# A change to a kernel

A Trainium2 kernel in Tile. Each change is traced through the code before it is run; then its result is given, and at the end why.

## The inputs

From the reference program:

~~~python
kernel_name = 'mk_adj_preln_d2_adj_256_1b63d0'
def setup_inputs(seed: int = 0):
    np.random.seed(seed)
    _w = jnp.asarray
    def _rec_inputs():
        import jax
        import jax.numpy as jnp
        _gk = jax.random.key(seed)
        x = -0.000929 + 1 * jax.random.normal(jax.random.fold_in(_gk, 1), (16, 1024, 256), jnp.float32)
        _w = (1.0 + jnp.arange(1024, dtype=jnp.float32)) ** -0.5
        _w = _w / _w.mean()
        _pij = jnp.clip(0.03125 * _w[:, None] * _w[None, :], 0.0, 1.0)
        _a = jax.random.uniform(jax.random.fold_in(_gk, 2), (16, 1024, 1024)) < _pij
        adj = _a.astype(jnp.int32)
        return x, adj
    x, adj = _rec_inputs()
    def _L0_gnn_setup():
        import jax, jax.numpy as jnp
        import numpy as np
        B, N, E, H = (2, 2048, 256, 4)
        DK = E // H
        key = jax.random.key(seed)
        ks = jax.random.split(key, 7)
        xav = lambda k, shape, fan_in, fan_out: jax.random.uniform(k, shape, minval=-1.0, maxval=1.0, dtype=jnp.float32) * np.sqrt(6.0 / (fan_in + fan_out))
        return {'node_embeddings': jax.random.normal(ks[0], (B, N, E), dtype=jnp.float32), 'adjacency_matrices': jax.random.randint(ks[1], (B, N, N), 0, 2, dtype=jnp.int32), 'Wq': xav(ks[2], (H, E, DK), E, DK), 'Wk': xav(ks[3], (H, E, DK), E, DK), 'Wv': xav(ks[4], (H, E, DK), E, DK), 'Wo': xav(ks[5], (E, E), E, E), 'bo': jnp.zeros((E,), dtype=jnp.float32)}
    _L0_gnn_all = _L0_gnn_setup()
    _L0_gnn_in = {k: v for k, v in _L0_gnn_all.items() if k in ('Wq', 'Wk', 'Wv', 'Wo', 'bo', )}
    del _L0_gnn_all
    def _L1_gnn_setup():
        import math
        import jax, jax.numpy as jnp
        import numpy as np
        B, N, E, H = (1, 4096, 256, 8)
        D = E // H
        key = jax.random.key(seed)
        ks = jax.random.split(key, 10)
        s = 1.0 / math.sqrt(E)
        return {'x': jax.random.normal(ks[0], (B, N, E), dtype=jnp.float32), 'adjacency': jax.random.randint(ks[1], (B, N, N), 0, 2, dtype=jnp.int32), 'Wq': jax.random.normal(ks[2], (E, E), dtype=jnp.float32) * s, 'bq': jnp.zeros((E,), dtype=jnp.float32), 'Wk': jax.random.normal(ks[3], (E, E), dtype=jnp.float32) * s, 'bk': jnp.zeros((E,), dtype=jnp.float32), 'Wv': jax.random.normal(ks[4], (E, E), dtype=jnp.float32) * s, 'bv': jnp.zeros((E,), dtype=jnp.float32), 'Wo': jax.random.normal(ks[5], (E, E), dtype=jnp.float32) * s, 'bo': jnp.zeros((E,), dtype=jnp.float32)}
    _L1_gnn_all = _L1_gnn_setup()
    _L1_gnn_in = {k: v for k, v in _L1_gnn_all.items() if k in ('Wq', 'bq', 'Wk', 'bk', 'Wv', 'bv', 'Wo', 'bo', )}
    del _L1_gnn_all
    return {
        "x": x,
        "adj": adj,
        "L0_gnn_Wq": _L0_gnn_in["Wq"],
        "L0_gnn_Wk": _L0_gnn_in["Wk"],
        "L0_gnn_Wv": _L0_gnn_in["Wv"],
        "L0_gnn_Wo": _L0_gnn_in["Wo"],
        "L0_gnn_bo": _L0_gnn_in["bo"],
        "L1_gnn_Wq": _L1_gnn_in["Wq"],
        "L1_gnn_bq": _L1_gnn_in["bq"],
        "L1_gnn_Wk": _L1_gnn_in["Wk"],
        "L1_gnn_bk": _L1_gnn_in["bk"],
        "L1_gnn_Wv": _L1_gnn_in["Wv"],
        "L1_gnn_bv": _L1_gnn_in["bv"],
        "L1_gnn_Wo": _L1_gnn_in["Wo"],
        "L1_gnn_bo": _L1_gnn_in["bo"],
    }
~~~

## The kernel

This version passes the check below. Parts that the changes do not touch are left out, as marked.

~~~python
import math
from contextlib import ExitStack
import concourse.bass as bass
import concourse.tile as tile
from concourse import mybir
from concourse.bass import ts
from concourse.masks import make_identity
from concourse._compat import with_exitstack
F32 = mybir.dt.float32
BF16 = mybir.dt.bfloat16
I32 = mybir.dt.int32
F8 = mybir.dt.float8e4
AF = mybir.ActivationFunctionType
ALU = mybir.AluOpType
PSUM = bass.MemoryType.PSUM
P = 128
EPS = 1e-5
HEADS = (4, 8)
LEAD = 2
SUM_MIN, SUM_MAX = 1e-15, 1e15
BIG = 1e20
MASKED = 1e30
MIN_INIT = 1e28
class Weights:
    pass
def load_weights(nc, const, a):
    w = Weights()
    def mat(src, name):
        t = const.tile([P, 2, 256], F32, tag=name, name=name)
        nc.scalar.dma_start(t, src.rearrange("(c p) f -> p c f", p=P))
        return t
    def row(src, name):
        t = const.tile([P, 256], F32, tag=name, name=name)
        nc.scalar.dma_start(t, src.partition_broadcast(P))
        return t
    def col(src, name):
        t = const.tile([P, 2], F32, tag=name, name=name)
        nc.scalar.dma_start(t, src.rearrange("(c p) -> p c", p=P))
        return t
    w.k, w.q, w.v, w.o = [], [], [], []
    for layer in range(2):
        for kind, mats in (("k", w.k), ("q", w.q), ("v", w.v), ("o", w.o)):
            mats.append(mat(a[f"w{kind}{layer}"], f"w{kind}{layer}"))
    w.bo = [row(a["bo0"], "bo0"), row(a["bo1"], "bo1")]
    w.bq = col(a["bq1"], "bq1")
    w.bk = col(a["bk1"], "bk1")
    w.bv = col(a["bv1"], "bv1")
    w.ident = const.tile([P, P], F32, tag="ident", name="ident")
    make_identity(nc, w.ident)
    w.identb = const.tile([P, P], BF16, tag="identb", name="identb")
    make_identity(nc, w.identb)
    w.ones = const.tile([P, 64], F32, tag="ones", name="ones")
    nc.gpsimd.memset(w.ones, 1.0)
    w.mhalf = const.tile([P, 4], F32, tag="mhalf", name="mhalf")
    nc.gpsimd.memset(w.mhalf, -0.5)
    return w
def fast_program(ctx, tc, a, w, chk):
    nc = tc.nc
    x, adj, out = a["x"], a["adj"], a["out"]
# ... lines 60 to 66 stand in the diff
    pp = ctx.enter_context(tc.tile_pool(name="pp", bufs=2))
    small = ctx.enter_context(tc.tile_pool(name="small", bufs=4))
    ps_s = ctx.enter_context(tc.tile_pool(name="ps_s", bufs=3, space=PSUM))
    ps_o = ctx.enter_context(tc.tile_pool(name="ps_o", bufs=1, space=PSUM))
    dram = ctx.enter_context(
        tc.tile_pool(name="dram", bufs=4, space=bass.MemoryType.DRAM)
    )
    nc.vector.memset(chk, 1.0)
# ... lines 75 to 94 stand in the diff
                self.loaded += 1
        def turn(self):
            t = self.turned
            src = self.src.pop(t)
            pt = psum_pair(f"pm_{self.b}_{t}").bitcast(BF16)[:, 0, :].rearrange(
                "p (k q) -> p k q", q=P
            )
            for k in range(NT):
                nc.tensor.transpose(pt[:, k, :], src[:, ts(k, P)], w.identb)
            nc.scalar.activation(
# ... lines 105 to 123 stand in the diff
                self.mv[half] = small.tile([P, 4, 2], F32, tag="mv", name=f"mv_{n}")
            mv = self.mv[half]
            for i in tiles:
# ... lines 127 to 153 stand in the diff
            self.hT[half] = actp.tile([P, 2, 512], F32, tag="hT", name=f"hT_{self.n}_{half}")
            pt = psum_pair(f"ph_{self.n}_{half}")
            for c in range(2):
                for i in range(4):
# ... lines 158 to 163 stand in the diff
                for c in range(2):
                    nc.tensor.matmul(
                        pq[:, m, :], wt[self.layer][:, c, ts(m, P)], self.hT[half][:, c, :],
                        start=(c == 0), stop=(c == 1),
                    )
            to = dst[:, :, ts(half, 512)]
            if self.layer == 0:
                if is_q:
                    nc.vector.tensor_copy(to, pq)
                else:
                    nc.scalar.copy(to, pq)
            else:
                for m in range(2):
                    if is_q:
                        nc.vector.tensor_scalar_add(to[:, m, :], pq[:, m, :], w.bq[:, m : m + 1])
                    else:
                        nc.scalar.activation(
                            to[:, m, :], pq[:, m, :], AF.Identity, bias=w.bk[:, m : m + 1]
                        )
        def k(self, half):
            self.kq(half, False)
        def q(self, half):
            self.kq(half, True)
        def values(self, half):
            pv = psum_pair(f"pv_{self.n}_{half}").rearrange("p a (t e) -> p (a t) e", e=E)
            for i in range(4):
                for c in range(2):
                    nc.tensor.matmul(
                        pv[:, i, :], self.hT[half][:, c, ts(i, P)], w.v[self.layer][:, c, :],
                        start=(c == 0), stop=(c == 1),
                    )
            nc.scalar.copy(self.v[:, ts(half, 4), :], pv)
# ... lines 196 to 209 stand in the diff
                st = Step()
                st.gr, st.j, st.n, st.last = self, j, f"{self.n}_{j}", j == n_j - 1
                yield st
        def count(self, p, start, stop):
            if start:
                self.s = ps_o.tile([P, 512], F32, tag="pz", name=f"pz_{self.n}")
            for r in range(self.per):
                nc.tensor.matmul(
                    self.s[r * self.D : (r + 1) * self.D, :], w.ones[:, : self.D], p[:, r, :],
                    start=start, stop=stop,
                )
        def copy_out(self):
            self.ob = work.tile([P, 512], F32, tag="o", name=f"o_{self.n}")
            nc.scalar.copy(self.ob, self.o)
        def lanes(self, t):
            return t.rearrange("r (c f) -> (r c) f", f=self.n_f)
        def spread(self):
            s = work.tile([P, 512], F32, tag="s", bufs=1, name=f"s_{self.n}")
            nc.scalar.copy(s, self.s)
            sd = dram.tile([self.per, 512], F32, tag=f"sd{self.layer}", name=f"sd_{self.n}")
            nc.sync.dma_start(sd, s.rearrange("(r d) q -> r d q", d=self.D)[:, 0, :])
            self.sn = small.tile([P, self.n_f], F32, tag="sn", name=f"sn_{self.n}")
            nc.sync.dma_start(self.sn, self.lanes(sd))
        def invert(self):
            vn = small.tile([P, self.n_f], F32, tag="vn", name=f"vn_{self.n}")
            nc.vector.reciprocal(vn, self.sn)
            vd = dram.tile([self.per, 512], F32, tag=f"vd{self.layer}", name=f"vd_{self.n}")
            nc.sync.dma_start(self.lanes(vd), vn)
            self.inv = work.tile([P, 512], F32, tag="inv", bufs=1, name=f"inv_{self.n}")
            for r in range(self.per):
                nc.sync.dma_start(
                    self.inv[r * self.D : (r + 1) * self.D, :], vd[r].partition_broadcast(self.D)
                )
        def test(self):
            c = chk[:, : self.n_f]
            for bound, op in ((SUM_MIN, ALU.is_ge), (SUM_MAX, ALU.is_le)):
                ok = small.tile([P, self.n_f], F32, tag="ok", name=f"ok_{self.n}_{op.name}")
# ... lines 247 to 267 stand in the diff
        D = gr.D
        st.ps = [psum_pair(f"ps_{st.n}_{i}") for i in range(2)]
        st.blocks = []
        for i in range(4):
            r, kt = (i, st.j) if gr.layer else (i % 2, 2 * st.j + i // 2)
            st.blocks.append((r, kt))
            nc.tensor.matmul(
                st.ps[i // 2][:, i % 2, :],
                gr.inp.kT[r * D : (r + 1) * D, gr.g, ts(kt, P)],
                gr.inp.qT[r * D : (r + 1) * D, gr.g, ts(gr.qh, 512)],
                start=True, stop=True,
            )
    def exponentials(st, between):
        gr = st.gr
        odd = st.j % 2
        st.p = pp.tile([P, 4, 512], F32, tag=f"p{odd}", bufs=2 if odd else 3, name=f"p_{st.n}")
        for i in range(2):
            half = st.p[:, ts(i, 2), :]
# ... lines 286 to 292 stand in the diff
            if i == 0:
                between()
    def weigh(st):
        gr = st.gr
        D = gr.D
        if st.j == 0:
            gr.o = ps_o.tile([P, 512], F32, tag="po", name=f"po_{gr.n}")
        for i, (r, kt) in enumerate(st.blocks):
            h = gr.g * gr.per + r
            nc.tensor.matmul(
                gr.o[r * D : (r + 1) * D, :], gr.inp.v[:, kt, h * D : (h + 1) * D],
                st.p[:, i, :], start=(kt == 0), stop=(kt == NT - 1),
            )
    def add_tiles(st):
        gr = st.gr
        t = work.tile([P, 2, 512], F32, tag="t", bufs=3, name=f"t_{st.n}")
        engine = nc.vector if st.j else nc.gpsimd
        engine.tensor_add(t, st.p[:, 0:2, :], st.p[:, 2:4, :])
# ... lines 311 to 360 stand in the diff
                    copy()
# ... lines 362 to 434 stand in the diff
        inp.add_bias(half)
    for half in range(QH):
        inp.turn(half)
        inp.k(half)
# ... lines 439 to 446 stand in the diff
            pb, w.bv[:, c : c + 1].to_broadcast([P, P]), w.o[1][:, c, :],
            start=(c == 0), stop=(c == 1),
        )
# ... lines 450 to 505 stand in the diff
    ps = ctx.enter_context(tc.tile_pool(name="vps", bufs=1, space=PSUM))
    row = work.tile([P, 1], F32, tag="row", name="row")
    nc.vector.tensor_reduce(row, chk, mybir.AxisListType.X, ALU.min)
    tot = ps.tile([1, 1], F32, tag="tot", name="tot")
    nc.tensor.matmul(tot, row, w.ones[:, 0:1], start=True, stop=True)
    bad = work.tile([1, 1], I32, tag="bad", name="bad")
    nc.vector.tensor_scalar(bad, tot, -1.0, float(P), op0=ALU.mult, op1=ALU.add)
    return bad
def careful_program(ctx, tc, a, w):
    nc = tc.nc
    x, adj, out = a["x"], a["adj"], a["out"]
    B, N, E = x.shape
    NT = N // P
    actp = ctx.enter_context(tc.tile_pool(name="cact", bufs=1))
    bv = actp.tile([P, E], F32, tag="bv", name="c_bv")
    nc.sync.dma_start(bv, a["bv1"].partition_broadcast(P))
    work = ctx.enter_context(tc.tile_pool(name="cwork", bufs=2))
    small = ctx.enter_context(tc.tile_pool(name="csmall", bufs=4))
    ps_s = ctx.enter_context(tc.tile_pool(name="cps_s", bufs=2, space=PSUM))
    ps_t = ctx.enter_context(tc.tile_pool(name="cps_t", bufs=2, space=PSUM))
    ps_o = ctx.enter_context(tc.tile_pool(name="cps_o", bufs=1, space=PSUM))
    def layer_of(b, layer, xt):
        H = HEADS[layer]
        D = E // H
        per = P // D
        scale = 1.0 / math.sqrt(D)
        hT = actp.tile([P, 2, N], F32, tag="hT", name=f"c_hT_{layer}")
        qT = actp.tile([P, 2, N], F32, tag="qT", name=f"c_qT_{layer}")
        kT = actp.tile([P, 2, N], F32, tag="kT", name=f"c_kT_{layer}")
        v = actp.tile([P, NT, E], F32, tag="v", name=f"c_v_{layer}")
        for t in range(NT):
            n = f"c_{layer}_{t}"
            stats = small.tile([P, nc.vector.BN_STATS_DIM], F32, tag="stats", name=f"st_{n}")
            nc.vector.bn_stats(stats, xt[:, t, :])
            mv = small.tile([P, 2], F32, tag="mv", name=f"mv_{n}")
            nc.vector.bn_aggr(mv, stats)
            ve = small.tile([P, 1], F32, tag="ve", name=f"ve_{n}")
            nc.vector.tensor_scalar_add(ve, mv[:, 1:2], EPS)
            rstd = small.tile([P, 1], F32, tag="rstd", name=f"rstd_{n}")
            nc.gpsimd.tensor_tensor(rstd, ve, w.mhalf[:, 0:1], ALU.pow)
            hn = work.tile([P, E], F32, tag="hn", name=f"hn_{n}")
            nc.vector.tensor_scalar(
                hn, xt[:, t, :], mv[:, 0:1], rstd, op0=ALU.subtract, op1=ALU.mult
            )
            pt = ps_t.tile([P, 2, P], F32, tag="t", name=f"pht_{n}")
            for c in range(2):
                nc.tensor.transpose(pt[:, c, :], hn[:, ts(c, P)], w.ident)
            nc.vector.tensor_scalar_max(hT[:, :, ts(t, P)], pt, 0.0)
        for t in range(NT):
            pv = ps_t.tile([P, E], F32, tag="t", name=f"c_pv_{layer}_{t}")
            for c in range(2):
                nc.tensor.matmul(
                    pv, hT[:, c, ts(t, P)], w.v[layer][:, c, :], start=(c == 0), stop=(c == 1)
                )
            if layer == 0:
                nc.scalar.copy(v[:, t, :], pv)
            else:
                nc.vector.tensor_add(v[:, t, :], pv, bv)
        for half in range(N // 512):
            for m in range(2):
                for wt, dst in ((w.k[layer], kT), (w.q[layer], qT)):
                    is_q = dst is qT
                    pq = ps_t.tile(
                        [P, 512], F32, tag="t", name=f"c_pq_{layer}_{half}_{m}_{int(is_q)}"
                    )
                    for c in range(2):
                        nc.tensor.matmul(
                            pq, wt[:, c, ts(m, P)], hT[:, c, ts(half, 512)],
                            start=(c == 0), stop=(c == 1),
                        )
                    to = dst[:, m, ts(half, 512)]
                    if layer == 0:
                        nc.vector.tensor_scalar_mul(to, pq, -1.0 if is_q else 1.0)
                    elif is_q:
                        nc.vector.tensor_scalar(
                            to, pq, w.bq[:, m : m + 1], -1.0, op0=ALU.add, op1=ALU.mult
                        )
                    else:
                        nc.vector.tensor_scalar_add(to, pq, w.bk[:, m : m + 1])
        for t in range(NT):
            n = f"c_{layer}_{t}"
            ad = work.tile([P, N], I32, tag="ad", name=f"ad_{n}")
            nc.sync.dma_start(ad, adj[b, ts(t, P), :])
            mask = work.tile([P, N], F32, tag="mask", name=f"mask_{n}")
            nc.gpsimd.tensor_scalar(
                mask, ad, 0.0, MASKED,
# ... lines 592 to 596 left out
            for h in range(H):
                c, r0 = h // per, (h % per) * D
                s = ps_s.tile([P, N], F32, tag="s", name=f"ps_{n}_{h}")
                for half in range(N // 512):
                    nc.tensor.matmul(
                        s[:, ts(half, 512)], qT[r0 : r0 + D, c, ts(t, P)],
                        kT[r0 : r0 + D, c, ts(half, 512)], start=True, stop=True,
                    )
                sm = work.tile([P, N], F32, tag="sm", name=f"sm_{n}_{h}")
                nc.vector.tensor_tensor_reduce(
                    out=sm, in0=s, in1=mask, scale=scale, scalar=MIN_INIT,
                    op0=ALU.add, op1=ALU.min, accum_out=low[:, h : h + 1],
                )
                p = work.tile([P, N], F32, tag="p", name=f"p_{n}_{h}")
# ... lines 611 to 614 left out
                for q in range(2):
                    pt = ps_t.tile([P, 4, P], F32, tag="t", name=f"ppt_{n}_{h}_{q}")
                    for k in range(4):
                        nc.tensor.transpose(pt[:, k, :], p[:, ts(4 * q + k, P)], w.ident)
                    sb = work.tile([P, 4, P], F32, tag="pT", name=f"pT_{n}_{h}_{q}")
                    nc.vector.tensor_copy(sb, pt)
                    for k in range(4):
                        kt = 4 * q + k
                        nc.tensor.matmul(
                            o[:, h, :], sb[:, k, :], v[:, kt, h * D : (h + 1) * D],
                            start=(kt == 0), stop=(kt == NT - 1),
                        )
            inv = small.tile([P, H], F32, tag="inv", name=f"inv_{n}")
            nc.vector.reciprocal(inv, tot)
            cat = work.tile([P, E], F32, tag="cat", name=f"cat_{n}")
            nc.vector.tensor_tensor(
                cat.rearrange("p (h d) -> p h d", h=H), o,
                inv.unsqueeze(2).to_broadcast([P, H, D]), ALU.mult,
            )
            pt = ps_t.tile([P, 2, P], F32, tag="t", name=f"pct_{n}")
            for c in range(2):
                nc.tensor.transpose(pt[:, c, :], cat[:, ts(c, P)], w.ident)
            catT = work.tile([P, 2, P], F32, tag="catT", name=f"catT_{n}")
            nc.vector.tensor_copy(catT, pt)
            py = ps_t.tile([P, E], F32, tag="t", name=f"py_{n}")
            for c in range(2):
                nc.tensor.matmul(
                    py, catT[:, c, :], w.o[layer][:, c, :], start=(c == 0), stop=(c == 1)
                )
            y = work.tile([P, E], F32, tag="y", name=f"y_{n}")
            nc.vector.tensor_add(y, py, w.bo[layer])
            nc.vector.tensor_add(xt[:, t, :], xt[:, t, :], y)
    with tc.For_i(0, B, 1) as b:
        xt = actp.tile([P, NT, E], F32, tag="x", name="c_x")
        nc.sync.dma_start(xt, x[b, :, :].rearrange("(t p) e -> p t e", p=P))
        for layer in range(2):
            layer_of(b, layer, xt)
        nc.sync.dma_start(out[b, :, :].rearrange("(t p) e -> p t e", p=P), xt)
@with_exitstack
def kernel_body(
    ctx: ExitStack,
# ... lines 656 to 672 left out
):
# ... lines 674 to 678 left out
    B = x.shape[0]
    const = ctx.enter_context(tc.tile_pool(name="const", bufs=1))
# ... lines 681 to 684 left out
    bad = verdict(ctx, tc, w, chk)
# ... lines 686 to 690 left out
def kernel(**inputs):
# ... lines 692 to 696 left out
    def given(name):
        return _np.asarray(inputs[name])
# ... lines 699 to 718 left out
    arrays, args = {}, []
    for name, a in laid.items():
        a = _np.ascontiguousarray(a)
        arrays[f"in_{name}_dram"] = a
        args.append(
# ... lines 724 to 728 left out
    args.append(
# ... lines 730 to 733 left out
    with _tile.TileContext(nc) as tc:
        kernel_body(tc, *args)
    r = _run(nc, [arrays], core_ids=[0])
    return r.results[0]["out_0_dram"]
~~~

## The check

Each version is built for the chip and then run in the instruction-level simulator with its race detector on. The run must end, and the outputs must be finite and agree with the reference within bounds. A version can fail by a data race, a semaphore race, a deadlock, NaN or inf, wrong values, a read of memory that it has not written, or a refusal by the build. The simulator fills memory that was never written with NaN and refuses most reads of bytes that still belong to an earlier tile. Tile gives a tile its slot at its first write; tiles of one tag take their slots in the order in which the code first writes them, while other ready work may be reordered; a deadlock over slots is found when the kernel is built.

## Change 1, to the kernel above

~~~diff
--- before.py
+++ after.py
@@ -60,7 +60,7 @@
     B, N, E = x.shape
     NT = N // P
     QH = N // 512
-    xp = ctx.enter_context(tc.tile_pool(name="xp", bufs=2))
+    xp = ctx.enter_context(tc.tile_pool(name="xp", bufs=3))
     adjp = ctx.enter_context(tc.tile_pool(name="adjp", bufs=3))
     actp = ctx.enter_context(tc.tile_pool(name="actp", bufs=2))
     work = ctx.enter_context(tc.tile_pool(name="work", bufs=2))
@@ -75,20 +75,18 @@
     def psum_pair(name):
         return ps_s.tile([P, 2, 512], F32, tag="ps_s", name=name)
     bo = [w.bo[0]]
-    def load_x(b):
-        t = xp.tile([P, NT, E], F32, tag="x", name=f"x_{b}")
-        for g in range(2):
-            nc.sync.dma_start(
-                t[:, ts(g, NT // 2), :],
-                x[b, ts(g, N // 2), :].rearrange("(t p) e -> p t e", p=P),
-            )
-        return t
+    xs = {}
+    def open_x(b, half):
+        t = xp.tile([P, 4, E], F32, tag=f"x{half}", name=f"x_{b}_{half}")
+        nc.sync.dma_start(t, x[b, ts(half, 512), :].rearrange("(t p) e -> p t e", p=P))
+        xs[b, half] = t
     class Mask:
         def __init__(self, b):
             self.b, self.src, self.loaded, self.turned = b, {}, 0, 0
-            self.m = actp.tile([P, NT, N], F8, tag="mask", name=f"mask_{b}")
         def load(self):
             t = self.loaded
+            if t == 0:
+                self.m = actp.tile([P, NT, N], F8, tag="mask", bufs=3, name=f"mask_{self.b}")
             if t < NT:
                 self.src[t] = adjp.tile([P, N], BF16, tag="adj", name=f"adj_{self.b}_{t}")
                 nc.gpsimd.dma_start(self.src[t], adj[self.b, ts(t, P), :])
@@ -105,19 +103,15 @@
                 self.m[:, :, ts(t, P)], pt, AF.Identity, bias=w.mhalf[:, 0:1], saturate=False
             )
             self.turned += 1
+            self.load()
         def second(self):
             nc.vector.tensor_scalar(
                 self.m, self.m, -0.5, 0.5, op0=ALU.not_equal, op1=ALU.subtract, saturate=False
             )
     class Inputs:
-        def __init__(self, b, layer, xt):
-            n = f"{b}_{layer}"
-            self.b, self.layer, self.x, self.n = b, layer, xt, n
-            self.hn, self.hT = {}, {}
-            self.qT = actp.tile([P, 2, N], F32, tag="qT", name=f"qT_{n}")
-            self.kT = actp.tile([P, 2, N], F32, tag="kT", name=f"kT_{n}")
-            self.v = actp.tile([P, NT, E], F32, tag="v", name=f"v_{n}")
-            self.mv, self.rstd = {}, {}
+        def __init__(self, b, layer):
+            self.b, self.layer, self.n = b, layer, f"{b}_{layer}"
+            self.hn, self.hT, self.mv, self.rstd = {}, {}, {}, {}
         def stats(self, half, tiles=range(4)):
             n = f"{self.n}_{half}"
             if 0 in tiles:
@@ -127,27 +121,27 @@
                 stats = small.tile(
                     [P, nc.vector.BN_STATS_DIM], F32, tag="stats", name=f"st_{n}_{i}"
                 )
-                nc.vector.bn_stats(stats, self.x[:, 4 * half + i, :])
+                nc.vector.bn_stats(stats, xs[self.b, half][:, i, :])
                 nc.vector.bn_aggr(mv[:, i, :], stats)
             if 3 in tiles:
                 ve = small.tile([P, 4], F32, tag="ve", name=f"ve_{n}")
-                nc.vector.tensor_scalar_add(ve, mv[:, :, 1], EPS)
+                nc.gpsimd.tensor_scalar_add(ve, mv[:, :, 1], EPS)
                 self.rstd[half] = small.tile([P, 4], F32, tag="rstd", name=f"rstd_{n}")
                 nc.gpsimd.tensor_tensor(self.rstd[half], ve, w.mhalf, ALU.pow)
-        def norm(self, half, tiles=range(4), engine=nc.vector):
+        def norm(self, half, tiles=range(4)):
             n = f"{self.n}_{half}"
             if 0 in tiles:
                 self.hn[half] = work.tile([P, 4, E], F32, tag="hn", name=f"hn_{n}")
             for i in tiles:
-                engine.tensor_scalar(
-                    self.hn[half][:, i, :], self.x[:, 4 * half + i, :],
+                nc.gpsimd.tensor_scalar(
+                    self.hn[half][:, i, :], xs[self.b, half][:, i, :],
                     self.mv[half][:, i, 0:1], self.rstd[half][:, i : i + 1],
                     op0=ALU.subtract, op1=ALU.mult,
                 )
         def add_bias(self, half):
-            xs = self.x[:, ts(half, 4), :]
+            rows = xs[self.b, half]
             nc.gpsimd.tensor_add(
-                xs, xs, bo[self.layer].unsqueeze(1).to_broadcast([P, 4, E])
+                rows, rows, bo[self.layer].unsqueeze(1).to_broadcast([P, 4, E])
             )
         def turn(self, half):
             hn = self.hn.pop(half)
@@ -158,6 +152,10 @@
                     nc.tensor.transpose(pt[:, c, ts(i, P)], hn[:, i, ts(c, P)], w.ident)
             nc.scalar.activation(self.hT[half], pt, AF.Relu)
         def kq(self, half, is_q):
+            if half == 0 and not is_q:
+                self.qT = actp.tile([P, 2, N], F32, tag="qT", name=f"qT_{self.n}")
+                self.kT = actp.tile([P, 2, N], F32, tag="kT", name=f"kT_{self.n}")
+                self.v = actp.tile([P, NT, E], F32, tag="v", name=f"v_{self.n}")
             wt, dst = (w.q, self.qT) if is_q else (w.k, self.kT)
             pq = psum_pair(f"pq_{self.n}_{half}_{int(is_q)}")
             for m in range(2):
@@ -196,14 +194,16 @@
     class Step:
         pass
     class Group:
-        def __init__(self, inp, mask, qh, g, cat):
-            self.inp, self.m, self.qh, self.g, self.cat = inp, mask.m, qh, g, cat
+        def __init__(self, inp, mask, qh, g, half):
+            self.inp, self.mask, self.qh, self.g, self.half = inp, mask, qh, g, half
             self.layer = inp.layer
             self.D = E // HEADS[self.layer]
             self.per = P // self.D
             self.scale = 1.0 / math.sqrt(self.D)
             self.n = f"{inp.n}_{qh}_{g}"
             self.n_f = self.per * 512 // P
+            self.last = qh == QH - 1 and g == 1
+            self.hurry = False
         def steps(self):
             n_j = NT if self.layer else NT // 2
             for j in range(n_j):
@@ -247,21 +247,23 @@
                 nc.gpsimd.tensor_scalar(ok, self.sn, bound, 1.0, op0=op, op1=ALU.mult)
                 nc.gpsimd.tensor_mul(c, c, ok)
         def normalize(self):
-            nc.gpsimd.tensor_mul(self.cat[:, self.g, :], self.ob, self.inv)
+            if self.g == 0:
+                self.half.cat = work.tile([P, 2, 512], F32, tag="cat", name=f"cat_{self.n}")
+            nc.gpsimd.tensor_mul(self.half.cat[:, self.g, :], self.ob, self.inv)
         def end_half(self):
             inp, qh = self.inp, self.qh
             py = psum_pair(f"py_{self.n}").rearrange("p a (t e) -> p (a t) e", e=E)
             for i in range(4):
                 for c in range(2):
                     nc.tensor.matmul(
-                        py[:, i, :], self.cat[:, c, ts(i, P)], w.o[self.layer][:, c, :],
+                        py[:, i, :], self.half.cat[:, c, ts(i, P)], w.o[self.layer][:, c, :],
                         start=(c == 0), stop=(c == 1),
                     )
-            xs = inp.x[:, ts(qh, 4), :]
-            nc.vector.tensor_add(xs, py, xs)
+            rows = xs[inp.b, qh]
+            nc.vector.tensor_add(rows, py, rows)
             if self.layer:
                 nc.sync.dma_start(
-                    out[inp.b, ts(qh, 512), :].rearrange("(t p) e -> p t e", p=P), xs
+                    out[inp.b, ts(qh, 512), :].rearrange("(t p) e -> p t e", p=P), rows
                 )
     def scores(st):
         gr = st.gr
@@ -286,7 +288,7 @@
             kt = st.blocks[2 * i][1]
             nc.vector.scalar_tensor_tensor(
                 out=half,
-                in0=gr.m[:, kt, ts(gr.qh, 512)].unsqueeze(1).to_broadcast([P, 2, 512]),
+                in0=gr.mask.m[:, kt, ts(gr.qh, 512)].unsqueeze(1).to_broadcast([P, 2, 512]),
                 scalar=BIG, in1=st.ps[i], op0=ALU.mult, op1=ALU.min,
             )
             nc.scalar.activation(half, half, AF.Exp, scale=gr.scale)
@@ -311,50 +313,34 @@
         if st.j:
             nc.gpsimd.tensor_add(t, t, gr.t)
         gr.t = t
-    def count_steps(st, steps, i):
-        gr = st.gr
-        if st.j in (3, 5, 7):
-            gr.count(steps[i - 3].p, st.j == 3, False)
-        if st.j >= 6:
-            gr.count(st.p, False, st.last)
-        elif st.j % 2:
-            one = steps[i - 1].p
-            nc.gpsimd.tensor_add(one, one, st.p)
     def layer_steps(inp, mask):
         steps = []
         for qh in range(QH):
-            cat = work.tile([P, 2, 512], F32, tag="cat", name=f"cat_{inp.n}_{qh}")
+            half = Step()
             for g in range(2):
-                steps += Group(inp, mask, qh, g, cat).steps()
+                steps += Group(inp, mask, qh, g, half).steps()
         return steps
     class Stream:
-        def __init__(self, steps, fill):
+        def __init__(self, steps):
             self.steps, self.due = steps, {}
-            for i, f in fill:
-                self.later(i, f)
-        def later(self, i, f):
-            self.due.setdefault(i, []).append(f)
-        def ahead(self, i):
-            scores(self.steps[i])
-            exponentials(self.steps[i], lambda: None)
-        def run(self, begin):
+        def later(self, i, f, *args):
+            self.due.setdefault(i, []).append((f, args))
+        def run(self):
             steps = self.steps
             n = len(steps)
-            for i in range(begin, n + LEAD):
+            for i in range(n + LEAD):
                 now = steps[i] if i < n else None
                 st = steps[i - LEAD] if i >= LEAD else None
                 if now:
                     scores(now)
                 copy = lambda: None
                 if st:
-                    gr = st.gr
                     weigh(st)
-                    if gr.layer:
-                        count_steps(st, steps, i - LEAD)
+                    if st.gr.layer:
+                        self.count_steps(i, st)
                     if st.last:
-                        copy = gr.copy_out
-                        if i < n + LEAD - 1:
-                            self.end_group(i, gr)
+                        copy = st.gr.copy_out
+                        self.end_group(i, st.gr)
                 if now:
                     exponentials(now, copy)
                 else:
@@ -362,73 +348,46 @@
                 one = steps[i - 1] if 1 <= i <= n else None
                 if one and one.gr.layer == 0:
                     add_tiles(one)
-                for f in self.due.pop(i, []):
-                    f()
+                for f, args in self.due.pop(i, []):
+                    f(*args)
+            while self.due:
+                for f, args in self.due.pop(min(self.due)):
+                    f(*args)
+        def count_steps(self, i, st):
+            gr = st.gr
+            if st.j % 2 == 0 and not (gr.hurry and st.j == NT - 2):
+                return
+            if gr.hurry and st.j >= NT - 2:
+                if st.last:
+                    self.counted(i, gr)
+                gr.count(st.p, False, st.last)
+            else:
+                one = self.steps[i - LEAD - 1].p
+                nc.gpsimd.tensor_add(one, one, st.p)
+                self.later(i + 2, gr.count, one, st.j == 1, st.last)
+        def counted(self, i, gr):
+            for entry in [e for e in self.due.get(i, []) if e[0] == gr.count]:
+                self.due[i].remove(entry)
+                gr.count(*entry[1])
         def end_group(self, i, gr):
             if gr.layer == 0:
                 gr.count(gr.t, True, True)
+            elif not gr.hurry:
+                i += 2
             self.later(i, gr.spread)
             self.later(i + 2, gr.invert)
             self.later(i + 3, gr.test)
-            self.later(i + (5 if gr.layer else 4), gr.normalize)
+            self.later(i + (5 if gr.layer and not gr.last else 4), gr.normalize)
             if gr.g == 1:
                 self.later(i + (7 if gr.layer else 5), gr.end_half)
-    def border(mine, old, nxt, mask, last, ahead):
-        def other(f, *args):
-            if nxt is not None:
-                getattr(nxt, f)(*args)
-        def turn(n=1):
-            for _ in range(n):
-                if mask is not None:
-                    mask.turn()
-                    mask.load()
-        turn(2)
-        other("turn", 0)
-        turn()
-        mine.stats(0)
-        mine.norm(0)
-        other("k", 0)
-        last.count(last.t, True, True)
-        last.spread()
-        other("add_bias", 0)
-        turn()
-        other("q", 0)
-        mine.turn(0)
-        mine.add_bias(0)
-        other("values", 0)
-        last.invert()
-        last.test()
-        turn()
-        other("stats", 1)
-        mine.k(0)
-        other("norm", 1)
-        turn()
-        mine.q(0)
-        old.second()
-        last.normalize()
-        last.end_half()
-        other("turn", 1)
-        other("add_bias", 1)
-        turn()
-        mine.values(0)
-        mine.stats(1)
-        other("k", 1)
-        mine.norm(1)
-        turn()
-        other("q", 1)
-        mine.turn(1)
-        mine.add_bias(1)
-        other("values", 1)
-        mine.k(1)
-        ahead(0)
-        mine.q(1)
-        ahead(1)
-        mine.values(1)
-    xs = {0: load_x(0)}
-    mask = Mask(0)
+    for b in range(2):
+        for half in range(QH):
+            open_x(b, half)
+    masks = [Mask(b) for b in range(B)]
+    inputs = [[Inputs(b, layer) for b in range(B)] for layer in range(2)]
     for t in range(3):
-        mask.load()
-    inp = Inputs(0, 0, xs[0])
+        masks[0].load()
+    inp = inputs[0][0]
     for half in range(QH):
         inp.stats(half)
         inp.norm(half)
@@ -439,8 +398,7 @@
         inp.q(half)
         inp.values(half)
     for t in range(NT):
-        mask.turn()
-        mask.load()
+        masks[0].turn()
     pb = psum_pair("pb")[:, 0, :E]
     for c in range(2):
         nc.tensor.matmul(
@@ -450,56 +408,70 @@
     bo1 = small.tile([P, E], F32, tag="bo1", bufs=1, name="bo1v")
     nc.vector.tensor_add(bo1, pb, w.bo[1])
     bo.append(bo1)
-    def next_inputs(b, at):
-        if b >= B:
-            return None, []
-        nxt = Inputs.__new__(Inputs)
-        def load():
-            xs[b] = load_x(b)
-            nxt.__init__(b, 0, xs[b])
-        def pieces(*tiles):
-            return lambda: nxt.norm(0, tiles, nc.gpsimd)
-        def new_mask():
-            masks[b] = Mask(b)
-            masks[b].load()
-        return nxt, [
-            (at, load),
-            (at + 2, lambda: nxt.stats(0, range(2))),
-            (at + 3, lambda: nxt.stats(0, range(2, 4))),
-            (at + 4, pieces(0)),
-            (at + 5, pieces(1, 2)),
-            (at + 6, pieces(3)),
-            (at - 4, new_mask),
-            (at - 3, lambda: masks[b].load()),
-            (at - 2, lambda: masks[b].load()),
-        ]
-    masks = {}
-    steps = layer_steps(inp, mask)
-    nxt, fill = next_inputs(1, 9)
-    stream = Stream(steps, fill)
-    stream.run(0)
+    steps = layer_steps(inputs[0][0], masks[0])
+    first, second = {0: 0}, {}
     for b in range(B):
-        more = b + 1 < B
-        mine = Inputs(b, 1, xs[b])
-        steps = layer_steps(mine, mask)
-        fill = []
-        nn = new = None
-        if more:
-            n1 = len(steps)
-            nn, starts = next_inputs(b + 2, n1 + 9)
-            fill += starts
-            new = masks.pop(b + 1)
-        last = stream.steps[-1].gr
-        after = Stream(steps, fill)
-        border(mine, mask, nxt, new, last, after.ahead)
-        if more:
-            mask = new
-            steps += layer_steps(nxt, mask)
-        stream, nxt = after, nn
-        stream.run(LEAD)
-    last = stream.steps[-1].gr
-    for f in (last.spread, last.invert, last.test, last.normalize, last.end_half):
-        f()
+        if b + 1 < B:
+            first[b + 1] = len(steps)
+            steps += layer_steps(inputs[0][b + 1], masks[b + 1])
+        second[b] = len(steps)
+        steps += layer_steps(inputs[1][b], masks[b])
+    steps[-1].gr.hurry = True
+    stream = Stream(steps)
+    later = stream.later
+    def norms(inp, half, i):
+        later(i, inp.stats, half, (0, 1))
+        later(i + 1, inp.stats, half, (2, 3))
+        later(i + 2, inp.norm, half, (0, 1))
+        later(i + 3, inp.norm, half, (2, 3))
+        later(i + 4, inp.add_bias, half)
+    def half_inputs(inp, half, at, mask=None):
+        later(at[0], inp.turn, half)
+        for i, f in zip(at[1:], (inp.k, inp.q, inp.values)):
+            if mask is not None:
+                later(i, mask.turn)
+            later(i, f, half)
+    for t in range(3):
+        later(t, masks[1].load)
+    for half in range(QH):
+        norms(inputs[0][1], half, 4 * half)
+    half_inputs(inputs[0][1], 0, (4, 5, 6, 7), masks[1])
+    half_inputs(inputs[0][1], 1, (9, 10, 11, 12), masks[1])
+    later(8, masks[1].turn)
+    later(13, masks[1].turn)
+    for b in range(B):
+        mine = inputs[1][b]
+        if b in second and b + 1 < B:
+            a = first[b + 1]
+            norms(mine, 0, a)
+            half_inputs(mine, 0, (a + 4, a + 5, a + 6, a + 7))
+            later(a + 13, masks[b].second)
+            d = 3 if b == 0 else 0
+            norms(mine, 1, a + 4 + d)
+            mask = masks[b + 2] if b + 2 < B else None
+            if mask is not None:
+                for t in range(3):
+                    later(a + 4 + t, mask.load)
+                later(a + 10 + d, mask.turn)
+                later(a + 11 + d, mask.turn)
+            half_inputs(mine, 1, (a + 9 + d, a + 10 + d, a + 11 + d, a + 12 + d))
+            c = second[b]
+            if b + 2 < B:
+                other = inputs[0][b + 2]
+                later(a + 7, open_x, b + 2, 0)
+                later(a + 11, open_x, b + 2, 1)
+                norms(other, 0, a + 12)
+                norms(other, 1, c + 2)
+                half_inputs(other, 0, (c + 2, c + 6, c + 10, c + 12), mask)
+                half_inputs(other, 1, (c + 8, c + 16, c + 18, c + 22), mask)
+            else:
+                last = inputs[1][b + 1]
+                norms(last, 0, c)
+                half_inputs(last, 0, (c + 4, c + 6, c + 8, c + 10))
+                norms(last, 1, c + 7)
+                half_inputs(last, 1, (c + 12, c + 14, c + 16, c + 18))
+                later(c + 20, masks[b + 1].second)
+    stream.run()
 def verdict(ctx, tc, w, chk):
     nc = tc.nc
     work = ctx.enter_context(tc.tile_pool(name="vwork", bufs=1))
~~~

### Trace

1. Hunks in order.
- `xp` bufs 2→3; `load_x` becomes `open_x`, with tiles [P,4,E] under tags `x0`/`x1`, kept in dict `xs`.
- `Mask.m` is allocated at the first `load`, tag `mask`, bufs=3; `turn` calls `load`.
- `Inputs` reads `xs[b, half]`; `ve` and `norm` move to GpSimd; qT/kT/v are allocated in `kq(0, False)`.
- `Group` holds `mask` and `half`; `cat` is allocated in `normalize` at g==0; `end_half` uses `xs`.
- `count_steps` is rewritten (PSUM tag `pz`, tags `p0`/`p1`); `end_group` delays change.
- `border` and `next_inputs` are removed; one `Stream` with `later` covers all batches.

2. Step numbers. B=16, NT=8, QH=2. Layer 0 has 16 steps (groups of 4), layer 1 has 32 (groups of 8). first[0]=0, first[1]=16, second[0]=32, first[2]=64, second[1]=80, first[15]=688, second[14]=704, second[15]=736, n=768. Write a=first[b+1], c=a+16. For b≥1, layer 1 of b−1 spans a−32..a−1 and layer 0 of b spans a−48..a−33.

3. SBUF per partition, in bytes. Added: x 24576 against 16384, mask 24576 against 16384, so +16384.
- const: 8×2048 + 2×1024 + 512 + 256 + 256 + about 128 = 19584.
- xp 24576; adjp 6144.
- actp: mask 24576, qT/kT/v 49152, hT 8192 = 81920.
- work: hn 8192, cat 8192, o 4096, s 2048, inv 2048, t 12288 = 36864.
- pp: 5×8192 = 40960.
- small: bo1 1024 plus about 1500.
The total is about 212,570 against 208 KiB = 212,992, the usable size that the Trainium skill, "SBUF — State Buffer", gives as approximate. About 400 bytes remain. The shape of `chk` and the lifetime of the pools against `careful_program` are in lines left out. It fits on the printed lines, narrowly. PSUM: 3×2 + `po` + `pz` = 8 banks, unchanged.

4. Is x[b] updated by layer 0 before layer 1 reads it? Layer-0 group 1 ends at step f+7, is weighed at f+9, and `end_half` falls at f+14; group 3 gives f+17 and f+22. For b=0: `norms(mine,0,16)` follows 14. Half 1 with d=3 starts at 16+4+3=23, after 22. For b≥1 both are over 20 steps earlier. For b=15: f=688 gives 702 and 710, against `norms` at 704 and 711. Each read follows its write.

5. Does `add_bias` alter x before `norm` reads it? It is at i+4, after the norms at i+2 and i+3. For `other` half 1 it is at c+6, before `end_half` at first[b+2]+22. Both orders are right.

6. Does each turn follow its norm? b=0 prologue: half 0 norms end at 3 and turn at 4; half 1 norms end at 7 and turn at 9. `mine` half 1: a+7+d, then a+9+d. `other`: a+15 then c+2; c+5 then c+8. `hn` (2 slots): mine0 is written a+2 and read a+4; mine1 a+6+d and a+9+d; other0 a+14 and a+18; other1 a+20 and a+24. At most two are live.

7. `hT` (2 slots). mine0 lives a+4..a+7, mine1 a+9+d..a+12+d, other0 c+2..c+12, other1 c+8..c+22. The next write at c+36 finds both released.

8. qT/kT/v (2 slots). Allocation order: L0(0), L0(1) at 5, L1(0) at 21, L0(2) at 38, L1(1) at 69. L1(0) takes L0(0)'s slot, last scored at 15 and weighed at 17. L0(2) takes L0(1)'s, last weighed at 33. L1(1) takes L1(0)'s, weighed at 65. Generally `mine.k` at a+5 follows a+1, and `other.k` at c+6 follows c+1. `last.k` at c+6 follows L0(15)'s weigh at c+1. Both halves are complete by a+15 (use at c) and c+22 (use at c+32). No slot waits on a later reader.

9. Mask tiles. masks[1]: loads at 0,1,2; turns at 5,6,7,8,10,11,12,13, which is eight. masks[b+2]: loads a+4..a+6; turns a+10+d, a+11+d, then c+6, c+10, c+12, c+16, c+18, c+22, eight again and before use at c+32. The `adj` slots are free by then: masks[1] finishes at 13 and masks[2] loads at 20. With three slots, mask b+2 is first written at a+10+d into the slot of mask b−1, last read at a−1. `second` for b runs at a+13, after layer 0 of b and before c. masks[15].second at 724 lies between 703 and 736. Each mask gets it once.

10. x slots (3 per tag). `open_x(b+2,0)` at a+7 takes the slot of x[b−1,0]. Its `end_half`: layer-1 group 1 ends a−17, is weighed a−15, +2, +7 = a−6. Half 1: group 3 ends a−1, is weighed a+1, giving a+10; `open_x(b+2,1)` is at a+11. One step of margin, in the right order, and the output DMA is a tracked reader.

11. New counting. With group start s, odd j is weighed at i=s+j+2; `one` = steps[i−3] = step j−1 gets `one+st.p`, after `weigh` read it at i−1. Counts run at s+5 (start, j==1), s+7, s+9, s+11 (stop). All eight kt are summed once. `end_group` at i=s+9 moves to s+11; its `spread` is appended after the count queued by `count_steps`, so it reads the finished sum. The next group writes `pz` at s+13, or at s+13 via `end_group` for a layer-0 successor. A layer-0 predecessor spreads at s+1, before s+5.

12. Are three `p0` slots enough? Even step j is written at s+j and last read at s+j+5; the reuse is at s+j+6. Odd step j (2 slots) is last read at s+j+2 and reused at s+j+4. Nothing circular arises.

13. `o` (2 slots) and `inv` (1 slot). Layer-1 last group: copy a+1, invert a+5, normalize a+7 (`gr.last` gives 4). Following layer-0 groups copy at a+5 and a+9; the second reuses the slot freed at a+7. The first inverts at a+7; the older entry in `due` runs normalize first. Non-last layer-1 groups: invert s+13, normalize s+16, next invert s+21. `cat`: the old half is read at a+10, new halves are written at a+9 and a+17.

14. The hurried group, s=760. j=5 at 767 queues a count at 769. j=6 at 768 counts p6 directly with start False, after the start at 765. j=7 at 769: `counted` matches the bound method by equality, issues the queued count, then p7 with stop. All eight are included. `spread` runs at 769; the `while` loop drains 771, 772, 773, 776.

15. Operands. The GpSimd `tensor_scalar_add` and `tensor_scalar` read `mv`, `rstd` and x, all in SBUF, so the PSUM ban of the Trainium skill, "PSUM — Partial Sum Buffer", is not touched. `bo[1]` is appended before `stream.run()`. The removed blocks held no hand-written waits; Tile derives them from the accesses.

16. Weighing. No fault is certain on the printed lines. The possible one is the space total of step 3, within about 400 bytes of the limit. The riskiest new access is the x reload into a slot still being stored, closed by `later(a + 11, open_x, b + 2, 1)` following `end_half` at a+10. The version is expected to pass, with a refusal for space as the next likeliest outcome.

Verdict before the run: it passes the check (chance of passing: 72 in 100).

### Result

The version passed the check. It also gave the right result on a Trainium2 chip.

## Why change 1 passed

A near version deadlocked:

~~~text
DeadlockException: Deadlock detected!
Tile x_3_2694 (needed by I-2695, InstDMACopy from kernel.py::81) is waiting for a slot of tag 'x' of pool 'xp' (bufs=3); all of that tag's slots are held by x_0_128, x_1_131, x_2_1258.
Tile ps_2_0_1_1_1_0_2849 (needed by I-2851, InstMatmult from kernel.py::278) is waiting for a slot of tag 'ps_s' of pool 'ps_s' (bufs=3); all of that tag's slots are held by ps_2_0_1_1_0_0_2805, ps_2_0_1_1_0_1_2806, pv_1_1_1_2823.
If the tiles on a line above must be live at the same time, raise bufs= for their tag or give some of them another tag.
  line 709, in kernel: with _tile.TileContext(nc) as tc:
~~~

From that version to this one (the hunks that bear on the fault; 5 others are left out):

~~~diff
--- before.py
+++ after.py
@@ -76,12 +76,9 @@
         return ps_s.tile([P, 2, 512], F32, tag="ps_s", name=name)
     bo = [w.bo[0]]
-    def load_x(b):
-        t = xp.tile([P, NT, E], F32, tag="x", name=f"x_{b}")
-        for g in range(2):
-            nc.sync.dma_start(
-                t[:, ts(g, NT // 2), :],
-                x[b, ts(g, N // 2), :].rearrange("(t p) e -> p t e", p=P),
-            )
-        return t
+    xs = {}
+    def open_x(b, half):
+        t = xp.tile([P, 4, E], F32, tag=f"x{half}", name=f"x_{b}_{half}")
+        nc.sync.dma_start(t, x[b, ts(half, 512), :].rearrange("(t p) e -> p t e", p=P))
+        xs[b, half] = t
     class Mask:
         def __init__(self, b):
@@ -463,9 +459,10 @@
             if b + 2 < B:
                 other = inputs[0][b + 2]
-                later(a + 9, open_x, b + 2)
-                norms(other, 0, a + 11)
-                norms(other, 1, a + 14)
+                later(a + 7, open_x, b + 2, 0)
+                later(a + 11, open_x, b + 2, 1)
+                norms(other, 0, a + 12)
+                norms(other, 1, c + 2)
                 half_inputs(other, 0, (c + 2, c + 6, c + 10, c + 12), mask)
-                half_inputs(other, 1, (c + 4, c + 16, c + 18, c + 22), mask)
+                half_inputs(other, 1, (c + 8, c + 16, c + 18, c + 22), mask)
             else:
                 last = inputs[1][b + 1]
~~~

The place where the near version failed is the reload of x into a three-slot tag. The rule comes from the code and the message: where `tc.manual_schedule()` makes each engine issue its instructions in the order written, a load that needs the slot of an old tile must be written after that tile's last reader on the same engine. With a = `first[b + 1]`, the last layer-1 group of batch b−1 is weighed at a+1, moved to a+3 by `i += 2`, and its `end_half` stores to `out` at a+10.

The near version ran `later(a + 9, open_x, b + 2)` on a whole-batch tile. At b=1, a=64, so `x_3` asked for a slot at step 73 while `x_0` was held until step 74. The message shows this: all slots of tag 'x' held by `x_0_128`, `x_1_131`, `x_2_1258`. The load likely stood ahead of the store on `nc.sync`. The `ps_s` line is likely a consequence: `norms(other, 0, a + 11)` puts `bn_stats` on `x_3` at step 75, ahead of the VectorE work that frees the score tiles of step 76, so step 77 (`ps_2_0_1_1_1_0`) gets no slot. That build gave no program.

This version splits x into tags `x0` and `x1`. Half 0 is stored at a−6 and reloaded at a+7. Half 1 is stored at a+10 and reloaded by `later(a + 11, open_x, b + 2, 1)`, with its first reader moved to `norms(other, 1, c + 2)`.

The trace in hindsight. Step 10 decided it: the stores at a−6 and a+10 precede the reloads at a+7 and a+11, and step 16 named that line. Step 16 did not name the failure that the line prevents; the near run shows it to be a slot deadlock at build. Step 3 rested on left-out lines (the shape of `chk`, the pool lifetimes) and on an estimate for the `small` pool; the other terms, with about 128 bytes estimated in `const`, recount to 210,048 bytes before that pool. The successful build settles that doubt about space.

To carry over. To be safe when a Tile change moves loads earlier in a hand-numbered schedule under `tc.manual_schedule()`, count for each tag the step at which the tile `bufs` first writes back is last read, its store DMA included, and check that the new first write comes after it.
